# A change to a kernel

A Trainium2 kernel in raw Bass. Each change is traced through the code before it is run; then its result is given, and at the end why.

## The inputs

From the reference program:

~~~python
kernel_name = 'mk_gnn_resnorm_d4_gnn_r16_5b4d64'
~~~

The reference program's inputs, by name, type and shape:

~~~text
x: float32 [3125, 256]
src: int32 [100000]
dst: int32 [100000]
edge_attr_4: float32 [100000, 4]
edge_attr_8: float32 [100000, 8]
edge_weight: float32 [100000]
node_vec: float32 [3125]
L0_gnn_Wq: float32 [256, 256]
L0_gnn_bq: float32 [256]
L0_gnn_Wk: float32 [256, 256]
L0_gnn_bk: float32 [256]
L0_gnn_Wv: float32 [256, 256]
L0_gnn_bv: float32 [256]
L0_gnn_Wt: float32 [2, 8]
L0_gnn_bt: float32 [8]
L0_gnn_Wo: float32 [256, 256]
L0_gnn_bo: float32 [256]
L1_gnn_w1_s: float32 [64, 64]
L1_gnn_w1_v: float32 [64, 64]
L1_gnn_wsc_s: float32 [64, 64]
L1_gnn_wsc_v: float32 [64, 64]
L1_gnn_w2_s: float32 [128, 64]
L1_gnn_w2_v: float32 [128, 64]
L1_gnn_fc_w1: float32 [8, 64]
L1_gnn_fc_w2: float32 [64, 64]
L1_gnn_fc_w3: float32 [64, 256]
L1_gnn_g_s: float32 [64]
L1_gnn_g_v: float32 [64]
L2_gnn_Wq: float32 [256, 256]
L2_gnn_bq: float32 [256]
L2_gnn_Wk: float32 [256, 256]
L2_gnn_bk: float32 [256]
L2_gnn_Wv: float32 [256, 256]
L2_gnn_bv: float32 [256]
L2_gnn_Wo: float32 [256, 256]
L2_gnn_bo: float32 [256]
L3_gnn_W1: float32 [256, 256]
L3_gnn_b1: float32 [256]
L3_gnn_W2: float32 [256, 256]
L3_gnn_b2: float32 [256]
~~~

## The kernel

This version passes the check below. Parts that the changes do not touch are left out, as marked.

~~~python
from contextlib import ExitStack
import numpy as np
import concourse.bass as bass
from concourse import mybir
F32 = mybir.dt.float32
I32 = mybir.dt.int32
BF16 = mybir.dt.bfloat16
ALU = mybir.AluOpType
ACT = mybir.ActivationFunctionType
AX = mybir.AxisListType
P = 128
N_NODES = 3125
N_EDGES = 100000
D = 256
H = 8
DH = D // H
HC = DH + 1
AC = H * HC
# ... lines 19 to 23 left out
NB = NT + 1
PAD_KEY = NB * P - 1
Q = 4
ME = Q * P
NM = (E_PAD + NB * (ME - 1)) // ME
U = 4
NM += -NM % U
NMA = NM + 6
NEG = -1.0e30
LN_EPS = 1e-5
CREDIT = U
class Macro:
    def __init__(self, i, off, before=0, per=U):
        self.i, self.off, self.before, self.per = i, off, before, per
        self.u, self.v = off % per, off % 2
    def done(self, lag=0):
        return self.i * self.per + (self.off + 1 + CREDIT - lag + self.before)
    def turns(self, n, lag=0):
        return self.i * n + ((self.off // self.per + 1 - lag) * n + self.before // self.per * n)
    def index(self):
        return self.i * self.per + self.off
class Chain:
    def __init__(self, engine, sem):
        self.e, self.sem, self.n, self.i, self.per, self.at = engine, sem, 0, 0, 0, 0
    def __call__(self, ins):
        ins.then_inc(self.sem, 1)
        self.n += 1
        return self.n
    def wait(self, n=None):
        self.e.wait_ge(self.sem, self.i * self.per + (self.n if n is None else n))
    def enter(self, i, per):
        self.i, self.per, self.at = i, per, self.n
    def leave(self, times):
        assert self.n - self.at == self.per, (self.n - self.at, self.per)
        self.n = self.at + self.per * times
        self.i = self.per = 0
def top(ap):
    return ap.bitcast(BF16)[..., 1::2]
def bcast(ap, axis, shape):
    return ap.unsqueeze(axis).to_broadcast(shape)
def gnn_kernel(nc, io, out):
    ctx = ExitStack()
    with ctx:
        def sb(name, shape, dt=F32):
            return ctx.enter_context(nc.sbuf_tensor(name, shape, dt))
        def sem(name):
            return ctx.enter_context(nc.semaphore(name))
        def dram(name, shape, dt=F32):
            return nc.dram_tensor(name, shape, dt, kind="Internal").ap()
        WD, WS = 3, 16
        TT = NMA * Q
        recs = {"d": dram("rec_d", [P * TT, WD]), "s": dram("rec_s", [P * TT, WS])}
        kv0 = dram("kv0", [NB * P, 2 * D])
        y1 = dram("y1", [NB * P, D])
        kv2 = dram("kv2", [NB * P, 2 * D])
        x3 = dram("x3", [NB * P, D])
        iota = sb("iota", [P, P])
        iota26 = sb("iota26", [P, NB])
        pcol = sb("pcol", [P, 1])
        ident = sb("ident", [P, P])
        ones = sb("ones", [P, P])
        x_sb = sb("x_sb", [P, NB, D])
        qz = sb("qz", [P, NB, D])
        acc_raw = sb("acc", [P, NB, AC + D])
        qp = acc_raw[:, :, AC:AC + D].bitcast(BF16)
        m_run = sb("m_run", [P, NB, H])
        jmap = {"d": sb("jmap_d", [1, NMA], I32), "s": sb("jmap_s", [1, NMA], I32)}
        deg = sb("deg", [P, NB])
        rec = {"d": sb("rec_sb_d", [P, U, Q, WD + 1]), "s": sb("rec_sb_s", [P, U, Q, WS])}
        all_d = sb("all_d", [P, TT, WD])
        gat = sb("gat", [P, U, Q, 2 * D])
        oh = sb("oh", [P, U, Q, P])
        big = sb("big", [P, 4 * Q * D])
        work = sb("work", [P, 2432])
        tri = work[:, 0:P]
        small = sb("small", [P, 640])
        wts = sb("wts", [P, 3 * 2 * D])
        rows = sb("rows", [P, 3 * D])
        by_src = sb("by_src", [P, 3, EC + EC // (NM // U)])
        ps = ctx.enter_context(nc.psum_tensor("ps", [P, 8, 512], F32))
        sems = {}
        credits = []
        def S(name):
            if name not in sems:
                sems[name] = sem(name)
            return sems[name]
        T = nc.tensor
        V = nc.vector
        A = nc.scalar
        G = nc.gpsimd
        s_bar = sem("s_bar")
        the_vchain = Chain(None, S("c_vector"))
        def vchain(e):
            the_vchain.e = e
            return the_vchain
        bars = [0]
        programs = {k: [] for k in ("sync", "gpsimd", "scalar", "vector", "tensor")}
        def phase(**fns):
            bars[0] += 1
            meet = 5 * bars[0]
            for name, todo in programs.items():
                todo.append((fns.get(name), meet))
        ai = acc_raw[:, :, :].rearrange("p a b -> p (a b)")
        FREE = {"at": 0}
# ... lines 128 to 153 left out
        RH = 8
# ... lines 155 to 201 left out
        phase(sync=consts_sync, vector=consts_vector, gpsimd=consts_gpsimd)
# ... lines 203 to 293 left out
                def turn(i, at_i):
                    for h in range(2):
                        if at_i is not None:
                            e.wait_ge(slot_of[h], at_i * (16 * RH) + 16 * RH)
                        at = i * (2 * RH) + h * RH
                        for w, col in parts:
                            o = rr[:, h, :, w]
                            if w == 0:
                                o = o.bitcast(I32)
                            A.activation(o, col[:, bass.ds(at, RH)], ACT.Copy).then_inc(S("s_ring_d"), 1)
                        A.activation(pring[:, h * RH:(h + 1) * RH], pos_i[:, bass.ds(at, RH)], ACT.Copy)\
                            .then_inc(S("s_ring_d"), 1)
# ... lines 306 to 313 left out
                        e.sem_inc(S("s_gp"), 1)
# ... lines 315 to 352 left out
                e.sem_inc(S("s_gp"), 1)
# ... lines 354 to 368 left out
        phase(sync=load, vector=place, tensor=totals)
        fill_ring, scatter = write_by_dst()
        load, place, totals = sort("s")
        phase(sync=load, vector=place, tensor=totals, scalar=fill_ring, gpsimd=scatter)
# ... lines 373 to 375 left out
        def stages(tag, *names, credit=CREDIT):
            made = {}
            for n in names:
                made[n] = sem(f"{tag}_{n}")
                credits.append((made[n], credit))
            return made
# ... lines 382 to 389 left out
        def project(tag, n_chunks, zin, loads, groups, evac, out_dma=None, prepare=None, prep_ws=None):
# ... lines 391 to 398 left out
            def load(e):
                for dst_ap, src_ap in loads:
                    e.dma_start(dst_ap, src_ap).then_inc(s_w, 16)
                if out_dma is not None:
                    with e.Fori(0, NB // 2) as i:
                        for u in range(2):
                            m = Macro(i, u, before, 2)
                            at = e.snap(m.index())
# ... lines 407 to 418 left out
            def tensor(e):
                e.wait_ge(s_w, loaded)
                e.wait_ge(s_ready, ready)
                with e.Fori(0, NB // 2) as i:
                    for u in range(2):
# ... lines 424 to 426 left out
                        for c in range(n_chunks):
                            last = T.transpose(ps[:, u, c * P:(c + 1) * P], xs[:, u, c * P:(c + 1) * P],
# ... lines 429 to 432 left out
                        for b, c0, c1, terms in groups:
                            for n, (c, w) in enumerate(terms):
                                last = T.matmul(ps[:, 2 + 2 * u + b, c0:c1], xt[:, u, c * P:(c + 1) * P], w,
                                                start=(n == 0), stop=(n == len(terms) - 1))
                        last.then_inc(s["mm"], 1)
            def scalar(e):
                with e.Fori(0, NB // 2) as i:
                    for u in range(2):
                        m = Macro(i, u, before, 2)
                        e.wait_ge(s["turn"], m.done())
                        e.wait_ge(s["mm"], m.done(2))
                        A.activation(xt[:, u, 0:wide], ps[:, u, 0:wide], ACT.Copy).then_inc(s["xt"], 1)
            def vector(e):
                c = vchain(e)
                if prepare:
                    prepare(e, c)
                e.wait_ge(s_w, loaded)
                if prep_ws:
                    prep_ws(e, c)
                c.wait()
                e.sem_inc(s_ready, 1)
                with e.Fori(0, NB // 2) as i:
                    for u in range(2):
                        m = Macro(i, u, before, 2)
                        e.wait_ge(s["mm"], m.done())
                        if out_dma is not None:
                            e.wait_ge(s_out[u], Macro(i, u, kept, 2).turns(16, 1) + 1)
                        evac(e, m, ps[:, 2 + 2 * u:4 + 2 * u, :], stage[:, u, :]).then_inc(s["evac"], 1)
# ... lines 461 to 474 left out
        def layernorm(tag, before=None, after=None, roots=()):
# ... lines 476 to 501 left out
            def scalar(e):
                for n, t in enumerate(todo):
                    e.wait_ge(s_act[0], n + 1)
                    A.activation(t, t, ACT.Sqrt).then_inc(s_act[1], 1)
            return vector, scalar
        def macro_loops(ahead, first, body, after=None, start=0, side=None):
# ... lines 508 to 525 left out
        def attention(L, k, table):
# ... lines 527 to 529 left out
            if not timed:
                s_hm, s_hr = sem(f"a{L}_hm"), sem(f"a{L}_hr")
                credits.append((s_hr, 3))
            s_rec = [sem(f"a{L}_rec{u}") for u in range(U)]
            s_gat = [sem(f"a{L}_gat{u}") for u in range(U)]
            s_go = sem(f"a{L}_go")
            cB = sem(f"a{L}_cB")
# ... lines 537 to 539 left out
            acc = acc_raw[:, :, 0:AC]
            r_sb = rec[k]
            oht = xs
            prod = big[:, 0:Q * D].rearrange("p (q c) -> p q c", q=Q)
            pvb = big[:, Q * D:Q * D + 2 * Q * AC].rearrange("p (u q c) -> p u q c", u=2, q=Q)
            col = lambda a, n: small[:, a:a + n]
            v4 = lambda a: a.rearrange("p (q h) -> p q h", q=Q)
            td, ab, sg, ln = (col(a, 4) for a in (0, 4, 8, 12))
            sc, t1, t2, sm = (col(a, 32) for a in (32, 64, 96, 128))
            ff = [col(a, 8) for a in (184, 416)]
            mq, mn, dd, mx = (col(a, 8) for a in (160, 168, 176, 192))
# ... lines 551 to 554 left out
            s3 = small[:, 288:336].bitcast(BF16)
            st3 = small[:, 336:400].bitcast(BF16)
            nh = [work[:, c:c + 256].bitcast(BF16) for c in (2048, 1024)]
            sel = small[:, 400:416].bitcast(BF16)
            bigI = work[:, 2304:2368].bitcast(BF16)
            identb = work[:, 2368:2432].bitcast(BF16)
            w0, w1, bt4 = rows[:, 0:8], rows[:, 8:16], rows[:, 16:48]
            bank7 = ps[:, 7, :]
            psQ = [ps[:, 1 + 2 * v * timed:3 + 2 * v * timed, :].rearrange("p b c -> p (b c)")
                   for v in range(2)]
            psO = [ps[:, 5 + v if timed else 3, 0:AC] for v in range(2)]
# ... lines 566 to 568 left out
            turned = ps[:, 0, 0:Q * P // 2].bitcast(BF16)
            q_lag, o_lag = (2, 2) if timed else (1, 1)
            r = recs["s"].rearrange("(p m q) w -> m p (q w)", p=P, q=Q)
            def record(e, m):
                at = e.snap(m.index() * Q)
# ... lines 574 to 582 left out
            def sync_a(e, m):
                at = e.snap(m.index())
# ... lines 585 to 601 left out
            def pool_a(e, m):
                have_record(e, m)
                e.wait_ge(s["pv"], m.done(U))
                e.sem_inc(S("s_gp"), 1)
                for q in range(Q):
                    e.indirect_dma_start(
                        out=gat[:, m.u, q, :], out_offset=None, in_=table,
                        in_offset=bass.IndirectOffsetOnAxis(ap=r_sb[:, m.u, q, 0:1].bitcast(I32), axis=0),
                    ).then_inc(s_gat[m.u], 16)
            def pool(e):
# ... lines 612 to 614 left out
                else:
                    def turn(e, M):
                        pool_a(e, M(AHEAD))
                        e.wait_ge(s_gat[M(0).u], M(0).turns(64))
                        weight_values(e, M(0), G)
                    macro_loops(AHEAD, pool_a, turn, start=START)(e)
            def transposes(e, m):
                e.wait_ge(s["oh"], m.done())
                e.wait_ge(s["oht"], m.done(1))
                for q in range(Q):
                    last = T.transpose(turned[:, q * P:(q + 1) * P], top(oh[:, m.u, q, :]), identb)
                last.then_inc(s["tr"], 1)
            def queries(e, m, some=range(Q), j=None):
                j = bucket(e, m) if j is None else j
                if some[0] == 0:
                    e.wait_ge(s["oht"], m.done())
                    e.wait_ge(s["prod"], m.done(q_lag))
                for q in some:
                    o = top(oht[:, m.v, q * P:(q + 1) * P])
                    to = psQ[m.v][:, q * D:(q + 1) * D]
                    T.matmul(to, o, qp[:, bass.ds(j, 1), 0:D], start=True, stop=False)
                    T.matmul(to, o, qp[:, bass.ds(j, 1), D:2 * D], start=False, stop=False)
                    last = T.matmul(to, o, top(qz[:, bass.ds(j, 1), :]), start=False, stop=True)
                if some[-1] == Q - 1:
                    last.then_inc(s["qx"], 1)
            def node_times(e, m):
# ... lines 641 to 644 left out
                for q in range(Q):
                    last = T.matmul(times[:, q, :], top(oht[:, m.v, q * P:(q + 1) * P]), tp[:, bass.ds(j, 1), :],
                                    start=True, stop=True)
                last.then_inc(s["tx"], 1)
            def maxima(e, m, z=None, ahead=None):
# ... lines 650 to 656 left out
                else:
# ... lines 658 to 667 left out
                    for q in range(Q):
                        last = T.matmul(bank7[:, 152 + q * H:160 + q * H], oht[:, m.v, q * P:(q + 1) * P], mn,
                                        start=True, stop=True)
                    last.then_inc(s["me"], 1)
            def sums(e, m, some=range(Q)):
                if some[0] == 0:
                    e.wait_ge(s["p"], m.done())
                    e.wait_ge(s["pv"], m.done())
                    e.wait_ge(s["flush"], m.done(o_lag))
                for q in some:
                    last = T.matmul(psO[m.v], oh[:, m.u, q, :], pvb[:, m.v, q, :], start=(q == 0), stop=(q == Q - 1))
                if some[-1] == Q - 1:
                    last.then_inc(s["sum"], 1)
            def node_scores(h, b, v):
                for q in range(Q):
                    c = q * H + h
                    T.matmul(ps[:, b, q * P:(q + 1) * P], sel[0:96, c:c + 1].to_broadcast([96, P]),
                             st3[0:96, :], start=(q == 0), stop=False)
                T.matmul(ps[:, b, :], bigI, nh[v], start=False, stop=True).then_inc(s_hm, 1)
            def tensor(e):
# ... lines 688 to 704 left out
                def turn(e, M):
                    if timed:
                        maxima(e, M(1), M(0))
                        sums(e, M(0), range(2, 3))
                        transposes(e, M(3))
                        sums(e, M(0), range(3, Q))
                        node_times(e, M(3))
                        queries(e, M(3))
                    else:
                        maxima(e, M(1), ahead=M(2))
                        transposes(e, M(3))
                        sums(e, M(0))
# ... lines 717 to 729 left out
            def act(e, m):
# ... lines 731 to 735 left out
                A.activation(pvb[:, m.v, :, :].rearrange("p q (h c) -> p q h c", c=HC)[:, :, :, DH],
                             v4(sm), ACT.Exp).then_inc(s["p"], 1)
                A.activation(ff[m.v], dd, ACT.Exp).then_inc(s["ef"], 1)
            def scalar(e):
                e.wait_ge(s_go, 1)
# ... lines 741 to 755 left out
                def turn(e, M):
                    if timed:
                        preload(e, M(1))
                        evac(e, M(3))
                        act(e, M(1))
                        record(e, M(1 + U))
                        log_times(e, M(2))
                    else:
                        act(e, M(1))
                        evac(e, M(3))
                macro_loops(0, None, turn, start=START, side=side.get("scalar"))(e)
            def one_hot(e, m, q):
                if q == 0:
                    have_record(e, m)
                    e.wait_ge(s["sum"], m.done(U))
                ins = V.tensor_scalar(oh[:, m.u, q, :], iota[:, :], r_sb[:, m.u, q, 1:2], None, ALU.is_equal)
                if q == Q - 1:
                    ins.then_inc(s["oh"], 1)
            def bucket(e, m):
                return e.value_load(jmap[k][0:1, bass.ds(m.index(), 1)], min_val=0, max_val=NB - 1)
# ... lines 776 to 798 left out
            def score_timed(c, e, a, z, nxt, b, y):
                e.wait_ge(s["qx"], a.done())
# ... lines 801 to 804 left out
                e.wait_ge(s["prod"], a.done())
# ... lines 806 to 817 left out
                V.tensor_reduce(mq, sc.rearrange("p (q h) -> p h q", q=Q), AX.X, ALU.max).then_inc(s["mq"], 1)
                if y:
                    add_sums(c, e, y, jy, k_fl)
                ja = bucket(e, a)
# ... lines 822 to 828 left out
                V.tensor_scalar(dg, ident[0:H, 0:H], mr, None, ALU.mult).then_inc(s["dg"], 1)
# ... lines 830 to 832 left out
                mj = m_run[:, bass.ds(ja, 1), :]
# ... lines 834 to 838 left out
                k_dd = c(V.tensor_tensor(dd, mj, mn, ALU.subtract))
                next(more)
                c.wait(k_dd)
                V.tensor_scalar(mj, mn, 1.0, None, ALU.mult).then_inc(s["f"], 1)
                next(more)
            def score_plain(c, e, a, _z, nxt, _b, y):
                e.wait_ge(s["qx"], a.done())
                multiply(e, a)
                jy = bucket(e, y) if y else None
                e.wait_ge(s["prod"], a.done())
# ... lines 849 to 860 left out
                V.tensor_tensor(s3[:, 64:96], r1, s3[:, 32:64], ALU.subtract).then_inc(s["s3"], 1)
                ja = bucket(e, a)
                if y:
                    k_fl = rescale(c, e, y, jy)
                for h in range(H):
                    e.wait_ge(s_hm, a.i * (U * H) + (a.off * H + h + 1))
                    V.tensor_reduce(mx[:, h:h + 1], ps[:, 4 + h % 3, :], AX.X, ALU.max)\
                        .then_inc(s_hr, 1)
                mj = m_run[:, bass.ds(ja, 1), :]
                e.wait_ge(s_hr, a.i * (U * H) + (a.off * H + H + 3))
                V.tensor_tensor(mn, mj, mx, ALU.max).then_inc(s["mq"], 1)
                if y:
                    add_sums(c, e, y, jy, k_fl)
                e.wait_ge(s["mq"], a.done())
                k_dd = c(V.tensor_tensor(dd, mj, mn, ALU.subtract))
                e.wait_ge(s["me"], a.done())
                c(V.tensor_tensor(v4(sm), v4(sc), v4(bank7[:, 152:184]), ALU.subtract))
                c.wait(k_dd)
                V.tensor_scalar(mj, mn, 1.0, None, ALU.mult).then_inc(s["f"], 1)
            def multiply(e, m):
                e.wait_ge(s_gat[m.u], m.turns(64))
                V.tensor_tensor(prod, psQ[m.v].rearrange("p (q c) -> p q c", q=Q), gat[:, m.u, :, 0:D],
                                ALU.mult).then_inc(s["prod"], 1)
            def weight_values(e, m, engine=V):
                e.wait_ge(s["p"], m.done())
                pw = pvb[:, m.v, :, :].rearrange("p q (h c) -> p q h c", c=HC)
                gv = gat[:, m.u, :, D:2 * D].rearrange("p q (h c) -> p q h c", c=DH)
                engine.tensor_tensor(pw[:, :, :, 0:DH], gv, pw[:, :, :, DH:HC].to_broadcast([P, Q, H, DH]),
                                ALU.mult).then_inc(s["pv"], 1)
            def rescale(c, e, m, j):
                aj = acc[:, bass.ds(j, 1), :].rearrange("p a (h c) -> p (a h) c", c=HC)
                e.wait_ge(s["ef"], m.done())
                e.wait_ge(s["flush"], m.done(1))
                return c(V.tensor_tensor(aj, aj, bcast(ff[m.v], 2, [P, H, HC]), ALU.mult))
            def add_sums(c, e, m, j, k_fl):
                aj = acc[:, bass.ds(j, 1), :].rearrange("p a (h c) -> p (a h) c", c=HC)
                c.wait(k_fl)
                e.wait_ge(s["sum"], m.done())
                V.tensor_tensor(aj, aj, psO[m.v].rearrange("p (h c) -> p h c", c=HC), ALU.add).then_inc(s["flush"], 1)
            def dve(e):
# ... lines 901 to 911 left out
                if timed:
                    e.sem_inc(S("c_nv"), 1)
                    c(V.memset(wts[:, :], 0.0))
                    e.wait_ge(S("s_wt"), 16 * 8)
                    left = small[:, 0:NB]
                    c(V.tensor_copy(tp[:, :, 0], deg[:, :]))
                    c.wait()
                    c(V.tensor_tensor(left, deg[:, :], tp[:, :, 0], ALU.subtract))
                    c.wait()
                    c(V.tensor_copy(tp[:, :, 1], left))
                    c.wait()
                    c(V.tensor_tensor(tp[:, :, 2], left, tp[:, :, 1], ALU.subtract))
                else:
                    c(V.tensor_scalar(bigI, ident[:, :], NEG, None, ALU.mult))
                    for b in range(3):
                        c(V.tensor_copy(sel[32 * b:32 * b + 32, :], ident[32 * b:32 * b + 32, 32 * b:32 * b + 32]))
                c.wait()
                e.sem_inc(s_go, 1)
                score = score_timed if timed else score_plain
                cc = Chain(e, cB)
                for m in range(AHEAD - 1):
                    for q in range(Q):
                        one_hot(e, Macro(0, m), q)
                if timed:
                    for _ in times_1(cc, e, Macro(0, 0)):
                        pass
                score(cc, e, Macro(0, 0), None, Macro(0, AHEAD - 1), Macro(0, 1), None)
                if START:
                    score(cc, e, Macro(0, 1), Macro(0, 0), Macro(0, 3), Macro(0, 2), None)
                first = cc.n
                per = cc_per[L]
                def turn(e, M):
                    c = Chain(e, cB)
                    z = M(START)
                    c.n = first + (z.off - START) * per
                    c.enter(z.i, U * per)
                    score(c, e, M(1 + START), z, M(AHEAD + START), M(2 + START), M(START - 1))
                    assert c.n - c.at == per, (L, c.n - c.at)
# ... lines 950 to 955 stand in the diff
        def qkv(tag, L, table):
            loads = []
            for n, x in enumerate("qkv"):
                loads.append((wk[:, :, n * D:(n + 1) * D], halves(io[f"L{L}_gnn_W{x}"])))
                loads.append((rows[:, n * D:(n + 1) * D], row_bcast(io[f"L{L}_gnn_b{x}"])))
            groups = [(0, 0, D, [(c, wk[:, c, 0:D]) for c in range(2)]),
                      (1, 0, 2 * D, [(c, wk[:, c, D:3 * D]) for c in range(2)])]
            def evac(e, m, pp, st):
                V.tensor_tensor(qz[:, bass.ds(m.index(), 1), :], pp[:, 0, 0:D], rows[:, 0:D], ALU.add)
                return V.tensor_tensor(st, pp[:, 1, :], rows[:, D:3 * D], ALU.add)
            project(tag, 2, x_sb, loads, groups, evac, store_rows(table, 2 * D))
        def add_to_x(e, m, pp, st):
            xj = x_sb[:, bass.ds(m.index(), 1), :]
            return V.tensor_tensor(xj, xj, pp[:, 0, 0:D], ALU.add)
        def out_proj(tag, L, prepare=None):
            def prep(e, c):
                if prepare:
                    prepare(e, c)
            def bias(e, c):
                c(V.tensor_tensor(x_sb[:, :, :], x_sb[:, :, :], bcast(rows[:, 0:D], 1, [P, NB, D]), ALU.add))
            loads = [(wk[:, :, 0:D], halves(io[f"L{L}_gnn_Wo"])), (rows[:, 0:D], row_bcast(io[f"L{L}_gnn_bo"]))]
            project(tag, 2, qz, loads, [(0, 0, D, [(c, wk[:, c, 0:D]) for c in range(2)])], add_to_x,
                    prepare=prep, prep_ws=bias)
        acc4 = acc_raw[:, :, 0:AC].rearrange("p j (h c) -> p j h c", c=HC)
        qz4 = qz[:, :, :].rearrange("p j (h c) -> p j h c", c=DH)
        def softmax_over_edges():
            gmax = small[:, 0:H]
            F = big[:, 0:NT * H]
            Fv = F.rearrange("p (j h) -> p j h", h=H)
            den = big[:, NT * H:2 * NT * H].rearrange("p (j h) -> p j h", h=H)
            part = small[:, 8:16]
            rz = small[:, 16:24]
            def vector(e):
                c = vchain(e)
                c(V.tensor_reduce(gmax, m_run[:, 0:NT, :].rearrange("p j h -> p h j"), AX.X, ALU.max))
                c.wait()
                V.tensor_tensor(Fv, m_run[:, 0:NT, :], bcast(gmax, 1, [P, NT, H]), ALU.subtract).then_inc(S("n0_f"), 1)
# ... lines 993 to 995 left out
                V.tensor_reduce(part, den.rearrange("p j h -> p h j"), AX.X, ALU.add).then_inc(S("n0_f"), 1)
# ... lines 997 to 1006 left out
            def scalar(e):
                e.wait_ge(S("n0_f"), 1)
                A.activation(F, F, ACT.Exp).then_inc(S("n0_e"), 1)
            def tensor(e):
                e.wait_ge(S("n0_f"), 2)
                T.matmul(ps[:, 7, 0:H], ones[:, :], part, start=True, stop=True).then_inc(S("n0_z"), 1)
# ... lines 1013 to 1018 left out
        phase(vector=v_ln, scalar=a_ln)
        INV_SQRT3 = 3.0 ** -0.5
        y_scale = MUL ** -0.5
        def layer1():
# ... lines 1023 to 1025 left out
            w_zero = sem("p1_zero")
# ... lines 1027 to 1044 left out
            def clear(e):
                V.memset(wts[:, 0:4 * P], 0.0).then_inc(w_zero, 1)
# ... lines 1047 to 1050 left out
            s_rec = [sem(f"e1_rec{u}") for u in range(U)]
            s_gat = [sem(f"e1_gat{u}") for u in range(U)]
            cB = sem("e1_cB")
            r_sb = rec["s"]
# ... lines 1055 to 1057 left out
            at = work[0:8, 0:512]
# ... lines 1059 to 1070 left out
            acc = acc_raw[:, :, 0:2 * D]
            def sync_a(e, m):
                i = e.snap(m.index())
                e.wait_ge(s["msg"], m.done(U))
                r = recs["s"].rearrange("(p m q) w -> m p (q w)", p=P, q=Q)
                e.dma_start(r_sb[:, m.u, :, :].rearrange("p q w -> p (q w)"),
                            r[bass.ds(i, 1)].rearrange("a p c -> p (a c)")).then_inc(s_rec[m.u], 16)
# ... lines 1078 to 1081 left out
            def pool_a(e, m):
                e.wait_ge(s_rec[m.u], m.turns(16))
                e.wait_ge(s["msg"], m.done(U))
                e.sem_inc(S("s_gp"), 1)
                for q in range(Q):
                    e.indirect_dma_start(
                        out=rows_y[m.u][:, q, :], out_offset=None, in_=y1,
                        in_offset=bass.IndirectOffsetOnAxis(ap=r_sb[:, m.u, q, 0:1].bitcast(I32), axis=0),
                    ).then_inc(s_gat[m.u], 16)
            def transposes(e, m):
                e.wait_ge(s_rec[m.u], m.turns(16))
                e.wait_ge(s["g2"], m.done(1))
                for q in range(Q):
                    last = T.transpose(ps[0:8, 0, q * P:(q + 1) * P], r_sb[:, m.u, q, 6:14], ident[:, :])
                last.then_inc(s["tr"], 1)
            def layer_1(e, m):
                e.wait_ge(s["at"], m.done())
                e.wait_ge(s["g1"], m.done(1))
                T.matmul(ps[0:64, 1, :], fc1, at, start=True, stop=True).then_inc(s["h1"], 1)
            def layer_2(e, m):
                e.wait_ge(s["g1"], m.done())
                e.wait_ge(s["g2"], m.done(1))
                e.sem_inc(S("s_pe"), 1)
                T.matmul(ps[0:64, 0, :], fc2, h1, start=True, stop=True).then_inc(s["h2"], 1)
            def layer_3(e, m):
                e.wait_ge(s["g2"], m.done())
                e.wait_ge(s["wr"], m.done(1))
                for q in range(Q):
                    last = T.matmul(psW[:, q].rearrange("p k n -> p (k n)"), h2[:, q * P:(q + 1) * P], fc3,
                                    start=True, stop=True)
                last.then_inc(s["w"], 1)
            def sums(e, m, q):
                if q == 0:
                    e.wait_ge(s["oh"], m.done())
                    e.wait_ge(s["msg"], m.done())
                    e.wait_ge(s["flush"], m.done(2))
                T.matmul(psDeg[m.v], top(oh[:, m.u, q, :]), top(ones[:, 0:1]), start=(q == 0), stop=(q == Q - 1))
                ins = T.matmul(ps[:, 5 + m.v, :], oh[:, m.u, q, :],
                               msg[m.v][:, q].rearrange("p c h n -> p (c h n)"),
                               start=(q == 0), stop=(q == Q - 1))
                if q == Q - 1:
                    ins.then_inc(s["sum"], 1)
            def tensor(e):
                e.wait_ge(S("e1_fc"), 48)
                e.wait_ge(S("e1_go"), 1)
                for m in range(2):
                    for part in (transposes, layer_1, layer_2, layer_3):
                        part(e, Macro(0, m))
                def turn(e, M):
                    transposes(e, M(2))
                    sums(e, M(0), 0)
                    layer_1(e, M(2))
                    sums(e, M(0), 1)
                    layer_2(e, M(2))
                    sums(e, M(0), 2)
                    sums(e, M(0), 3)
                    layer_3(e, M(2))
                macro_loops(0, None, turn)(e)
            def act(e, m):
                e.wait_ge(s["tr"], m.done())
                e.wait_ge(s["h1"], m.done(1))
                A.activation(at, ps[0:8, 0, :], ACT.Copy).then_inc(s["at"], 1)
                e.wait_ge(s["h1"], m.done())
                e.wait_ge(s["h2"], m.done(1))
                A.activation(h1, ps[0:64, 1, :], ACT.Silu, scale=8.0 ** -0.5).then_inc(s["g1"], 1)
                e.wait_ge(s["h2"], m.done())
                e.wait_ge(s["w"], m.done(1))
                A.activation(h2, ps[0:64, 0, :], ACT.Silu, scale=MUL ** -0.5).then_inc(s["g2"], 1)
                e.wait_ge(s["w"], m.done())
                e.wait_ge(s["wr"], m.done(1))
                for q in range(Q):
                    last = A.activation(wac[:, q], psW[:, q, 0:3:2, :], ACT.Copy, scale=r_sb[:, m.u, q, 2:3])
                last.then_inc(s["wac"], 1)
            def one_hot(e, m, q):
                if q == 0:
                    e.wait_ge(s_rec[m.u], m.turns(16))
                    e.wait_ge(s["sum"], m.done(U))
                ins = V.tensor_scalar(oh[:, m.u, q, :], iota[:, :], r_sb[:, m.u, q, 1:2], None, ALU.is_equal)
                if q == Q - 1:
                    ins.then_inc(s["oh"], 1)
            def messages(c, e, m, nxt):
# ... lines 1163 to 1167 left out
                e.wait_ge(s_gat[m.u], m.turns(64))
# ... lines 1169 to 1177 left out
                e.wait_ge(s["sum"], m.done(2))
# ... lines 1179 to 1188 left out
            def add_sums(c, e, m):
                j = e.value_load(jmap["s"][0:1, bass.ds(m.index(), 1)], min_val=0, max_val=NB - 1)
                e.wait_ge(s["flush"], m.done(1))
                e.wait_ge(s["sum"], m.done())
                dj, aj = deg[:, bass.ds(j, 1)], acc[:, bass.ds(j, 1), :]
                V.tensor_tensor(dj, dj, psDeg[m.v], ALU.add)
                V.tensor_tensor(aj, aj, ps[:, 5 + m.v, :], ALU.add).then_inc(s["flush"], 1)
            def dve(e):
# ... lines 1197 to 1200 left out
                e.sem_inc(S("e1_go"), 1)
# ... lines 1202 to 1204 left out
                cc = Chain(e, cB)
                messages(cc, e, Macro(0, 0), Macro(0, 2))
                per = cc.n
                def turn(e, M):
                    c = Chain(e, cB)
                    c.n = per * M(1).off
                    c.enter(M(1).i, U * per)
                    messages(c, e, M(1), M(3))
                    assert c.n - c.at == per
                    add_sums(c, e, M(0))
# ... lines 1215 to 1218 left out
            s_act = (sem("o1_go"), sem("o1_root"))
            def scale(e):
# ... lines 1221 to 1223 left out
                e.sem_inc(s_act[0], 1)
# ... lines 1225 to 1229 left out
            def root(e):
                e.wait_ge(s_act[0], 1)
                A.activation(deg[:, :], deg[:, :], ACT.Sqrt).then_inc(s_act[1], 1)
# ... lines 1233 to 1244 left out
            def rms(e, c, s_act):
# ... lines 1246 to 1250 left out
                c(V.tensor_reduce(st_[:, NB:2 * NB], sq[:, :, MUL:D], AX.X, ALU.add))
                c.wait()
                c(V.tensor_scalar(st_[:, NB:2 * NB], st_[:, NB:2 * NB], 1.0 / 3.0, None, ALU.mult))
                c.wait()
                rstd(e, c, s_act, 1, st_, 1.0 / MUL, tmp_)
                zs = qz[:, :, 0:MUL]
                zv = qz[:, :, MUL:D]
                c(V.tensor_tensor(zs, zs, bcast(st_[:, 0:NB], 2, [P, NB, MUL]), ALU.mult))
                c(V.tensor_tensor(zv, zv, bcast(st_[:, NB:2 * NB], 2, [P, NB, 3 * MUL]), ALU.mult))
                c.wait()
                c(V.tensor_tensor(zs, zs, bcast(rows[:, 0:MUL], 1, [P, NB, MUL]), ALU.mult))
                for d in range(3):
                    zd = qz[:, :, (d + 1) * MUL:(d + 2) * MUL]
                    c(V.tensor_tensor(zd, zd, bcast(rows[:, MUL:2 * MUL], 1, [P, NB, MUL]), ALU.mult))
                c.wait()
                xs_ = x_sb[:, :, 0:MUL]
                c(V.tensor_tensor(xs_, xs_, zs, ALU.add))
                for d in range(3):
                    xd = x_sb[:, :, MUL + d::3]
                    c(V.tensor_tensor(xd, xd, qz[:, :, (d + 1) * MUL:(d + 2) * MUL], ALU.add))
                c.wait()
                return 1
            v1_, a1_ = layernorm("l1", before=rms, roots=[small[:, 192:192 + 2 * NB]])
            phase(vector=v1_, scalar=a1_)
        layer1()
        def softmax_by_node(e, c):
            den = acc4[:, :, :, DH]
            c(V.tensor_scalar(den, den, 1e-30, None, ALU.max))
            c.wait()
            c(V.reciprocal(big[:, 0:NB * H].rearrange("p (j h) -> p j h", h=H), den))
            c.wait()
            rden = big[:, 0:NB * H].rearrange("p (j h) -> p j h", h=H)
            for h in range(H):
                c(V.tensor_tensor(qz4[:, :, h, :], acc4[:, :, h, 0:DH], bcast(rden[:, :, h], 2, [P, NB, DH]),
                                  ALU.mult))
# ... lines 1286 to 1292 stand in the diff
        def layer3():
            s = stages("e3", "rec", "oh", "sum", "flush")
            s_gat = [sem(f"e3_gat{u}") for u in range(U)]
            r_sb = rec["d"]
            acc = acc_raw[:, :, 0:D]
            def record(e, m):
                at = e.snap(m.index() * Q)
                e.wait_ge(s["sum"], m.done(U))
                A.activation(r_sb[:, m.u, :, 0:WD], all_d[:, bass.ds(at, Q), :], ACT.Copy).then_inc(s["rec"], 1)
            def sync(e):
                e.dma_start(x3.rearrange("(j p) c -> p j c", p=P), x_sb[:, :, :]).then_inc(S("e3_x"), 16)
                e.wait_ge(S("e3_x"), 16)
            def pool_a(e, m):
                e.wait_ge(s["rec"], m.done())
                e.wait_ge(s["sum"], m.done(U))
                e.sem_inc(S("s_gp"), 1)
                for q in range(Q):
                    e.indirect_dma_start(
                        out=gat[:, m.u, q, 0:D], out_offset=None, in_=x3,
                        in_offset=bass.IndirectOffsetOnAxis(ap=r_sb[:, m.u, q, 0:1].bitcast(I32), axis=0),
                    ).then_inc(s_gat[m.u], 16)
            def pool(e):
                e.wait_ge(S("e3_x"), 16)
                macro_loops(3, pool_a, lambda e, M: pool_a(e, M(3)))(e)
            def pe(e, m):
                e.wait_ge(s["oh"], m.done())
                e.wait_ge(s_gat[m.u], m.turns(64))
                e.wait_ge(s["flush"], m.done(2))
                for q in range(Q):
                    last = T.matmul(ps[:, 5 + m.v, 0:D], oh[:, m.u, q, :], gat[:, m.u, q, 0:D],
                                    start=(q == 0), stop=(q == Q - 1))
                last.then_inc(s["sum"], 1)
            def tensor(e):
                macro_loops(0, None, lambda e, M: pe(e, M(0)))(e)
            def dve_a(e, m):
                e.wait_ge(s["rec"], m.done())
                e.wait_ge(s["sum"], m.done(U))
                for q in range(Q):
                    last = V.tensor_scalar(oh[:, m.u, q, :], iota[:, :], r_sb[:, m.u, q, 1:2],
                                           r_sb[:, m.u, q, 2:3], ALU.is_equal, ALU.mult)
                last.then_inc(s["oh"], 1)
            def dve_b(e, m):
                j = e.value_load(jmap["d"][0:1, bass.ds(m.index(), 1)], min_val=0, max_val=NB - 1)
                e.wait_ge(s["flush"], m.done(1))
                e.wait_ge(s["sum"], m.done())
                aj = acc[:, bass.ds(j, 1), :]
                V.tensor_tensor(aj, aj, ps[:, 5 + m.v, 0:D], ALU.add).then_inc(s["flush"], 1)
            def dve(e):
                V.memset(acc, 0.0).then_inc(S("e3_z"), 1)
# ... lines 1342 to 1354 left out
            def bias(e, c):
# ... lines 1356 to 1362 left out
            def normalize(e, c, s_act):
# ... lines 1364 to 1371 left out
                e.sem_inc(s_act[0], 1)
# ... lines 1373 to 1400 left out
        def _(e):
            for counter, start in credits:
                e.sem_inc(counter, start)
# ... lines 1404 to 1449 left out
~~~

## The check

Each version is built for the chip and then run in the instruction-level simulator with its race detector on. The run must end, and the outputs must be finite and agree with the reference within bounds. A version can fail by a data race, a semaphore race, a deadlock, NaN or inf, wrong values, a read of memory that it has not written, or a refusal by the build. The simulator fills memory that was never written with NaN and refuses most reads of bytes that still belong to an earlier tile.

## Change 1, to the kernel above

~~~diff
--- before.py
+++ after.py
@@ -950,6 +950,264 @@
                 macro_loops(0, None, turn)(e)
             phase(sync=sync, gpsimd=pool, scalar=scalar, tensor=tensor, vector=dve)
         cc_per = {0: 16, 2: 7}
+        def attention_by_node(table):
+            s = stages("a2", "far", "oh", "tr", "oht", "qx", "prod", "s3", "st", "sp", "mq", "me", "f", "ef", "p",
+                       "pv", "sum", "rs", "flush")
+            s_hm, s_hr = sem("a2_hm"), sem("a2_hr")
+            credits.append((s_hr, 3))
+            s_rec = [sem(f"a2_rec{u}") for u in range(U)]
+            s_gat = [sem(f"a2_gat{u}") for u in range(U)]
+            s_go = sem("a2_go")
+            cB = sem("a2_cB")
+            PAIRS = H // 2
+            acc = acc_raw[:, :, 0:AC]
+            r_sb = rec["s"]
+            oht = [work[:, u * 512:(u + 1) * 512] for u in range(U)]
+            nh = [wts[:, u * 256:(u + 1) * 256].bitcast(BF16) for u in range(U)]
+            st3 = [wts[0:24, 1024 + v * 256:1280 + v * 256].bitcast(BF16) for v in range(2)]
+            prod = big[:, 0:Q * D].rearrange("p (q c) -> p q c", q=Q)
+            pvb = big[:, Q * D:Q * D + 2 * Q * AC].rearrange("p (u q c) -> p u q c", u=2, q=Q)
+            away = big[:, 3136:3648].rearrange("p (q n) -> p q n", q=Q)
+            col = lambda a, n: small[:, a:a + n]
+            v4 = lambda a: a.rearrange("p (q h) -> p q h", q=Q)
+            s3 = [col(v * 96, 96).rearrange("p (q k h) -> p q k h", q=Q, k=3) for v in range(U)]
+            sm = col(384, 32)
+            mn, dd, mx = col(416, 8), col(424, 8), col(432, 8)
+            ff = [col(440 + 8 * v, 8) for v in range(2)]
+            sel = col(456, 4).bitcast(BF16)
+            sel_f = col(464, 8)
+            bigI = work[:, 2304:2368].bitcast(BF16)
+            identb = work[:, 2368:2432].bitcast(BF16)
+            turned = ps[:, 0, 0:256].bitcast(BF16)
+            scores = ps[0:24, 0, 256:512].bitcast(BF16)
+            psQ = ps[:, 1:3, :].rearrange("p b c -> p (b c)")
+            psH = [ps[:, 3 + 2 * v:5 + 2 * v, :] for v in range(2)]
+            psO = ps[:, 7, 0:AC]
+            at_edge = ps[:, 7, 288:288 + Q * H]
+            r = recs["s"].rearrange("(p m q) w -> m p (q w)", p=P, q=Q)
+            def load_record(e, m):
+                at = e.snap(m.index())
+                e.wait_ge(s["prod"], m.done(U))
+                e.dma_start(r_sb[:, m.u, :, :].rearrange("p q w -> p (q w)"),
+                            r[bass.ds(at, 1)].rearrange("a p c -> p (a c)")).then_inc(s_rec[m.u], 16)
+            sync = macro_loops(U, load_record, lambda e, M: load_record(e, M(U)), start=1)
+            def gather(e, m):
+                e.wait_ge(s_rec[m.u], m.turns(16))
+                e.wait_ge(s["pv"], m.done(U))
+                e.sem_inc(S("s_gp"), 1)
+                for q in range(Q):
+                    e.indirect_dma_start(
+                        out=gat[:, m.u, q, :], out_offset=None, in_=table,
+                        in_offset=bass.IndirectOffsetOnAxis(ap=r_sb[:, m.u, q, 0:1].bitcast(I32), axis=0),
+                    ).then_inc(s_gat[m.u], 16)
+            def weight_values(e, m):
+                e.wait_ge(s_gat[m.u], m.turns(64))
+                e.wait_ge(s["p"], m.done())
+                pw = pvb[:, m.v, :, :].rearrange("p q (h c) -> p q h c", c=HC)
+                gv = gat[:, m.u, :, D:2 * D].rearrange("p q (h c) -> p q h c", c=DH)
+                G.tensor_tensor(pw[:, :, :, 0:DH], gv, pw[:, :, :, DH:HC].to_broadcast([P, Q, H, DH]),
+                                ALU.mult).then_inc(s["pv"], 1)
+            def pool_turn(e, M):
+                weight_values(e, M(0))
+                gather(e, M(U))
+            pool = macro_loops(U, gather, pool_turn, start=1)
+            def bucket(e, m):
+                return e.value_load(jmap["s"][0:1, bass.ds(m.index(), 1)], min_val=0, max_val=NB - 1)
+            def turn_one_hots(e, m):
+                e.wait_ge(s["oh"], m.done())
+                e.wait_ge(s["oht"], m.done(1))
+                e.wait_ge(s["sp"], m.done(2))
+                for q in range(Q):
+                    last = T.transpose(turned[:, q * P:(q + 1) * P], top(oh[:, m.u, q, :]), identb)
+                last.then_inc(s["tr"], 1)
+            def queries(e, m):
+                j = bucket(e, m)
+                e.wait_ge(s["oht"], m.done())
+                e.wait_ge(s["prod"], m.done(1))
+                for q in range(Q):
+                    o = top(oht[m.u][:, q * P:(q + 1) * P])
+                    to = psQ[:, q * D:(q + 1) * D]
+                    T.matmul(to, o, qp[:, bass.ds(j, 1), 0:D], start=True, stop=False)
+                    T.matmul(to, o, qp[:, bass.ds(j, 1), D:2 * D], start=False, stop=False)
+                    last = T.matmul(to, o, top(qz[:, bass.ds(j, 1), :]), start=False, stop=True)
+                last.then_inc(s["qx"], 1)
+            def turn_scores(e, m):
+                e.wait_ge(s["s3"], m.done())
+                e.wait_ge(s["oht"], m.done(-1))
+                for q in range(Q):
+                    last = T.transpose(scores[:, q * P:(q + 1) * P],
+                                       top(s3[m.u][:, q].rearrange("p k h -> p (k h)")), identb)
+                last.then_inc(s["st"], 1)
+            def node_scores(e, m, pair):
+                if pair == 0:
+                    e.wait_ge(s["sp"], m.done())
+                e.wait_ge(s_hr, m.i * (U * PAIRS) + (m.off * PAIRS + pair + 2))
+                to = psH[pair % 2]
+                for n in range(2):
+                    T.matmul(to[:, n, :], bigI, nh[m.u], start=True, stop=False)
+                for n in range(2):
+                    h = 2 * pair + n
+                    last = T.matmul(to[:, n, :], sel[0:24, h:h + 1].to_broadcast([24, P]), st3[m.v],
+                                    start=False, stop=True)
+                last.then_inc(s_hm, 1)
+            def maxima_at_edges(e, m):
+                e.wait_ge(s["mq"], m.done())
+                for q in range(Q):
+                    last = T.matmul(at_edge[:, q * H:(q + 1) * H], oht[m.u][:, q * P:(q + 1) * P], mn,
+                                    start=True, stop=True)
+                last.then_inc(s["me"], 1)
+            def sums(e, m, some):
+                if some[0] == 0:
+                    e.wait_ge(s["pv"], m.done())
+                    e.wait_ge(s["flush"], m.done(1))
+                for q in some:
+                    last = T.matmul(psO, oh[:, m.u, q, :], pvb[:, m.v, q, :], start=(q == 0), stop=(q == Q - 1))
+                if some[-1] == Q - 1:
+                    last.then_inc(s["sum"], 1)
+            def tensor_turn(e, M, start=False):
+                a, z = M(0), M(-1)
+                node_scores(e, a, 2)
+                if not start:
+                    sums(e, z, range(2))
+                node_scores(e, a, 3)
+                if not start:
+                    sums(e, z, range(2, Q))
+                maxima_at_edges(e, a)
+                turn_one_hots(e, M(3))
+                node_scores(e, M(1), 0)
+                node_scores(e, M(1), 1)
+                turn_scores(e, M(2))
+                queries(e, M(3))
+            def tensor(e):
+                m = [Macro(0, n) for n in range(3)]
+                e.wait_ge(s_go, 1)
+                turn_one_hots(e, m[0])
+                queries(e, m[0])
+                turn_one_hots(e, m[1])
+                turn_scores(e, m[0])
+                queries(e, m[1])
+                turn_one_hots(e, m[2])
+                turn_scores(e, m[1])
+                queries(e, m[2])
+                node_scores(e, m[0], 0)
+                node_scores(e, m[0], 1)
+                tensor_turn(e, lambda lag: Macro(0, lag), start=True)
+                macro_loops(0, None, lambda e, M: tensor_turn(e, lambda lag: M(1 + lag)))(e)
+            def one_hots(e, m):
+                e.wait_ge(s_rec[m.u], m.turns(16))
+                e.wait_ge(s["sum"], m.done(U))
+                for q in range(Q):
+                    last = A.activation(away[:, q, :], iota[:, :], ACT.Abs, scale=-1.0, bias=r_sb[:, m.u, q, 1:2])
+                last.then_inc(s["far"], 1)
+                e.wait_ge(s["far"], m.done())
+                A.activation(oh[:, m.u, :, :], away, ACT.Relu, scale=-1.0, bias=1.0).then_inc(s["oh"], 1)
+            def keep_one_hots(e, m):
+                e.wait_ge(s["tr"], m.done())
+                A.activation(nh[m.u], turned, ACT.Identity, scale=-1.0, bias=1.0)
+                A.activation(oht[m.u], turned, ACT.Copy).then_inc(s["oht"], 1)
+            def keep_scores(e, m):
+                e.wait_ge(s["st"], m.done())
+                A.activation(st3[m.v], scores, ACT.Copy).then_inc(s["sp"], 1)
+            def exponents(e, m):
+                e.wait_ge(s["f"], m.done())
+                e.wait_ge(s["sum"], m.done(2))
+                A.activation(pvb[:, m.v, :, :].rearrange("p q (h c) -> p q h c", c=HC)[:, :, :, DH],
+                             v4(sm), ACT.Exp).then_inc(s["p"], 1)
+                A.activation(ff[m.v], dd, ACT.Exp).then_inc(s["ef"], 1)
+            def scalar_turn(e, M):
+                one_hots(e, M(3))
+                exponents(e, M(0))
+                keep_one_hots(e, M(3))
+                keep_scores(e, M(2))
+            def scalar(e):
+                m = [Macro(0, n) for n in range(3)]
+                e.wait_ge(s_go, 1)
+                one_hots(e, m[0])
+                keep_one_hots(e, m[0])
+                one_hots(e, m[1])
+                keep_one_hots(e, m[1])
+                keep_scores(e, m[0])
+                one_hots(e, m[2])
+                keep_one_hots(e, m[2])
+                keep_scores(e, m[1])
+                macro_loops(0, None, scalar_turn, start=1)(e)
+            def multiply(e, m):
+                e.wait_ge(s_gat[m.u], m.turns(64))
+                e.wait_ge(s["qx"], m.done())
+                V.tensor_tensor(prod, psQ.rearrange("p (q c) -> p q c", q=Q), gat[:, m.u, :, 0:D],
+                                ALU.mult).then_inc(s["prod"], 1)
+            def split_scores(c, e, m):
+                t = s3[m.u]
+                e.wait_ge(s["prod"], m.done())
+                k = c(V.tensor_reduce(t[:, :, 0, :], prod.rearrange("p q (h c) -> p q h c", c=DH), AX.X, ALU.add))
+                c.wait(k)
+                k = c(V.tensor_tensor(t[:, :, 1, :], t[:, :, 0, :], top(t[:, :, 0, :]), ALU.subtract))
+                c.wait(k)
+                V.tensor_tensor(t[:, :, 2, :], t[:, :, 1, :], top(t[:, :, 1, :]), ALU.subtract).then_inc(s["s3"], 1)
+            def by_head(j):
+                return acc[:, bass.ds(j, 1), :].rearrange("p a (h c) -> p (a h) c", c=HC)
+            def rescale(e, m, j):
+                e.wait_ge(s["ef"], m.done())
+                e.wait_ge(s["flush"], m.done(1))
+                V.tensor_tensor(by_head(j), by_head(j), bcast(ff[m.v], 2, [P, H, HC]), ALU.mult)\
+                    .then_inc(s["rs"], 1)
+            def add_sums(e, m, j):
+                e.wait_ge(s["rs"], m.done())
+                e.wait_ge(s["sum"], m.done())
+                V.tensor_tensor(by_head(j), by_head(j), psO.rearrange("p (h c) -> p h c", c=HC), ALU.add)\
+                    .then_inc(s["flush"], 1)
+            def vector_turn(c, e, M, start=False):
+                a, z = M(0), M(-1)
+                ja = bucket(e, a)
+                jz = None if start else bucket(e, z)
+                mj = m_run[:, bass.ds(ja, 1), :]
+                for pair in range(PAIRS):
+                    e.wait_ge(s_hm, a.i * (U * PAIRS) + (a.off * PAIRS + pair + 1))
+                    V.tensor_reduce(mx[:, 2 * pair:2 * pair + 2], psH[pair % 2], AX.X, ALU.max).then_inc(s_hr, 1)
+                e.wait_ge(s_hr, a.i * (U * PAIRS) + (a.off * PAIRS + PAIRS + 3))
+                V.tensor_tensor(mn, mj, mx, ALU.max).then_inc(s["mq"], 1)
+                multiply(e, M(2))
+                e.wait_ge(s["mq"], a.done())
+                k_dd = c(V.tensor_tensor(dd, mj, mn, ALU.subtract))
+                e.wait_ge(s["me"], a.done())
+                c(V.tensor_tensor(v4(sm), s3[a.u][:, :, 0, :], v4(at_edge), ALU.subtract))
+                c.wait(k_dd)
+                V.tensor_scalar(mj, mn, 1.0, None, ALU.mult).then_inc(s["f"], 1)
+                split_scores(c, e, M(2))
+                if not start:
+                    add_sums(e, z, jz)
+                rescale(e, a, ja)
+            def vector(e):
+                c = vchain(e)
+                c(V.memset(acc, 0.0))
+                c(V.memset(m_run[:, :, :], NEG))
+                c(V.tensor_copy(identb, ident[:, :]))
+                c(V.tensor_scalar(bigI, ident[:, :], NEG, None, ALU.mult))
+                c(V.tensor_tensor(sel_f[0:24, :], ident[0:24, 0:8], ident[0:24, 8:16], ALU.add))
+                c(V.tensor_scalar(qz[:, :, :], qz[:, :, :], DH ** -0.5, None, ALU.mult))
+                c.wait()
+                c(V.tensor_tensor(sel[0:24, :], sel_f[0:24, :], ident[0:24, 16:24], ALU.add))
+                for part in range(2):
+                    c.wait()
+                    c(V.tensor_copy(qp[:, :, part * D:(part + 1) * D], qz[:, :, :]))
+                    c.wait()
+                    c(V.tensor_tensor(qz[:, :, :], qz[:, :, :], qp[:, :, part * D:(part + 1) * D], ALU.subtract))
+                c.wait()
+                e.sem_inc(s_go, 1)
+                cc = Chain(e, cB)
+                for n in range(2):
+                    multiply(e, Macro(0, n))
+                    split_scores(cc, e, Macro(0, n))
+                vector_turn(cc, e, lambda lag: Macro(0, lag), start=True)
+                first, per = cc.n, 4
+                def turn(e, M):
+                    c = Chain(e, cB)
+                    c.n = first + M(0).off * per
+                    c.enter(M(0).i, U * per)
+                    vector_turn(c, e, lambda lag: M(1 + lag))
+                    assert c.n - c.at == per
+                macro_loops(0, None, turn)(e)
+            phase(sync=sync, gpsimd=pool, scalar=scalar, tensor=tensor, vector=vector)
         wk = wts[:, :].rearrange("p (c n) -> p c n", c=2)
         def halves(w):
             return w.rearrange("(c p) n -> p c n", p=P)
@@ -1286,7 +1544,7 @@
             c.wait()
         def layer2():
             qkv("p2", 2, kv2)
-            attention(2, "s", kv2)
+            attention_by_node(kv2)
             out_proj("o2", 2, prepare=softmax_by_node)
             v, a = layernorm("l2")
             phase(vector=v, scalar=a)
~~~

### Trace

1. The hunks in order.
 - Hunk 1 adds `attention_by_node(table)`. It creates 18 stages with credit 4, `s_hm`, `s_hr` (credit 3), `s_rec`, `s_gat`, `s_go` and `cB`.
 - SBUF views: `oht` in `work` 0:2048; `nh` in `wts` 0:1024; `st3` in `wts` 1024:1536; `prod`, `pvb`, `away` in `big`; `s3` to `sel_f` in `small`.
 - PSUM: bank 0 `turned`/`scores`, 1-2 `psQ`, 3-6 `psH`, 7 `psO`/`at_edge`.
 - New programs for sync, pool, PE, ACT and DVE.
 - Hunk 2: `layer2` calls it in place of `attention(2, "s", kv2)`.

2. Do the views overlap or overrun? `big`: `prod` 0:1024, `pvb` 1024 + 2·4·264 = 3136, `away` 3136:3648, size 4096. `small`: `s3` 4·96 = 384, `sm` to 416, `mn`/`dd`/`mx` to 440, `ff` to 456, `sel` 456:460, `sel_f` 464:472, size 640. `work`: `oht` to 2048, `bigI` 2304, `identb` 2368. `wts` is 3·2·256 = 1536, exactly filled. The qkv weights in `wts` belong to an earlier phase. Nothing is allocated. Closed.

3. Turn counts. `macro_loops` is left out. In the old pool program `weight_values(e, M(0), G)` appears only in a loop with `start=START`, so macro 0 must be covered and `start` reads as extra leading turns. Under that reading scalar, pool and sync make NM+1 turns; tensor and vector make one by hand plus NM. All handle a = 0..NM. Highest indices: one-hots and queries NM+3, gathers and records NM+4. `NMA = NM + 6` holds these; the filling of the tail records is in lines left out.

4. Start-up, by wait. Credits make `done()` of macro n equal n+5, and lag 4 equal n+1.
 - PE: one-hots 0, queries 0, one-hots 1, scores 0 (waits `s3` 0 and `oht` 1), queries 1 (`prod` 0), one-hots 2 (`oht` 1, `sp` 0), scores 1, queries 2 (`prod` 1).
 - ACT: one-hot and keep 0, one-hot and keep 1, `keep_scores` 0, one-hot and keep 2, `keep_scores` 1.
 - DVE: multiply/split 0, then 1, each needing only `qx` and a gather among the first four.
 No cycle; `done(-1)` in `turn_scores` asks for keep m+1, which ACT issues before `keep_scores` m.

5. A middle turn a. PE: `node_scores` a,2 needs the reduce of a,0. `sums(z)` needs `pv(z)`, which comes from `p(z)` in ACT turn z, from `f(z)` in DVE turn z. `maxima` needs `mq(a)`. `turn_one_hots(a+3)` needs `oh(a+3)`: ACT issues it before `exponents(a)`, waiting only `sum(a-1)`, which precedes it on PE. `turn_scores(a+2)` needs `s3(a+2)`, made in DVE turn a after `me(a)` but before `add_sums(z)`. It also needs `oht(a+3)`, after `exponents(a)`, which needs `f(a)` and `sum(a-2)`. `queries(a+3)` needs `prod(a+2)`, same DVE turn. DVE `multiply(a+2)` needs `qx(a+2)`, PE turn a-1. Pool: `gather(a+4)` follows `weight_values(a)`, while DVE only wants gather a+2. Record a+4 waits `prod(a)`. Is there a loop? Every wait points to an earlier turn or an earlier place; closed.

6. The last turn, a = NM: `queries(NM+3)` waits `prod(NM+2)`, issued in DVE turn NM; `one_hots(NM+3)` waits `sum(NM-1)`, issued in PE turn NM; `rescale(NM)` waits `ef(NM)`. `sums(NM)` is never issued and nothing waits for it. `rescale(NM)` scales numerators and denominator alike.

7. Bank 0: can a transpose write while ACT reads the other half? The Trainium skill's PSUM page says two engines on one bank × quadrant collide even at disjoint columns. PE alternates: `turn_one_hots(m)` waits `oht` m-1 and `sp` m-2, `turn_scores(m)` waits `oht` m+1. When one-hots a+3 write, the last scores issued were a+1, evacuated under `sp` m-2; when scores a+2 write, keep a+3 has ended. Each write follows the preceding read.

8. Bank 7: `psO` and `at_edge` share it. `sums(z)` opens with start at q=0 and ends at q=3 before `maxima_at_edges(a)`, so that start cannot clear an open group. DVE reads `at_edge` of z before `f(z)` in its queue; `sums(z)` waits `pv(z)`, hence `f(z)`. Does `f` finishing imply the `sm` read finished? The PSUM page calls the VectorE queue strict FIFO, and ACT's read of `sm` leans on the same order. `maxima(a)` waits `mq(a)`, issued after `add_sums` of the previous turn; next `sums` waits `flush` lag 1.

9. Banks 3-6: for g = 4m+pair the wait is g+2 with credit 3, so g-1 reduces are done, up to g-2, the last user of that pair of banks. DVE's final wait 4a+7 means 4a+4 reduces, so `mx` is whole. Within a bank, `bigI` starts and `sel` accumulates. Banks 1-2: `queries` waits `prod` lag 1; each column group finishes before the next start.

10. Slot reuse. `oht`/`nh` slot m%4: `tr(m)` follows PE's `maxima` and `node_scores` of m-4. `st3[m%2]`: `st(m)` follows `node_scores(m-2, 3)`. `oh`: `sum` lag 4. `pvb`: `sum` lag 2. `s3`: split a+2 replaces a-2, whose transposes precede scores already reduced. `gat`: `pv` lag 4, behind `multiply` through `f` and `p`. `r_sb`: `prod` lag 4, which follows the gather and, through `qx`, the one-hot. `sm`, `dd`: `rescale` waited for `ef`.

11. DVE read-after-write. The VectorE page warns that the drain does not order these. `mx` uses the `s_hr` wait, `mn` `mq`, `prod` its own wait, both splits `c.wait(k)`, `acc` the `rs` and `flush` waits. `mj` from the previous turn: `rescale` waited `ef`, which followed `f`. ACT's `away` to `Relu` uses `far`. Chain: two splits of 2, then a turn of 4, give `first` = 8; each turn counts `dd`, `sm` and two split steps = 4, matching `per` and the assertion.

12. Values. `Relu(1-|r-iota|)` is the one-hot for whole numbers; `nh` is 1 minus its transpose. `sel` row k·8+h selects head h, matching the `(k h)` order, and the three tops sum to the score. Unfilled record slots have an empty one-hot, query 0 and a finite exponent that the zero one-hot removes.

13. Legality. Transposes write bf16 into bf16 PSUM views in aligned pairs; GpSimd's `tensor_tensor` touches only `pvb` and `gat`; DVE takes one PSUM input per instruction; `sel[0:24]` and `st3` both start at partition 0. Do `bias=1.0` immediates build? The ScalarE page allows immediates for scale and bias. A K=24 matmul after a K=128 one in one bank is a possible row-tile question, but both start at row 0 and PE matmuls finish in program order. No refusal shows.

14. No fault was found. The riskiest access is `maxima_at_edges` beside `psO` in bank 7, closed by its `mq` wait behind the earlier `flush`; next is bank 0, closed by `e.wait_ge(s["oht"], m.done(-1))`. Residual doubt lies in the unseen `macro_loops` and tail records. The forecast is a pass.

Verdict before the run: it passes the check (chance of passing: 80 in 100).

### Result

The version passed the check. It also gave the right result on a Trainium2 chip.

## Why change 1 passed

A near version failed with a data race:

~~~text
PsumBankConflict: PSUM bank conflict (core 0): PE WRITE(ps) and the earlier Activation READ(ps) both use PSUM bank 0, partitions 0-31, and nothing orders them: the earlier instruction is Activation instruction #4059 and engine PE is only synchronized with Activation instructions through #4057.
Prior Instruction I-2040 : ACT Activation out=[dt.float32@work_set+512:[[2432, 128], [1, 512]]] in=[dt.bfloat16@ps_set:[[8192, 128], [1, 512]], 0, 1, 0] func=ActivationFunctionType.Copy  update:S[a2_oht]++1
[cut]
~~~

From that version to this one (the hunks that bear on the fault; 4 others are left out):

~~~diff
--- before.py
+++ after.py
@@ -1017,4 +1017,5 @@
                 e.wait_ge(s["oh"], m.done())
                 e.wait_ge(s["oht"], m.done(1))
+                e.wait_ge(s["sp"], m.done(2))
                 for q in range(Q):
                     last = T.transpose(turned[:, q * P:(q + 1) * P], top(oh[:, m.u, q, :]), identb)
@@ -1033,8 +1034,8 @@
             def turn_scores(e, m):
                 e.wait_ge(s["s3"], m.done())
-                e.wait_ge(s["sp"], m.done(1))
+                e.wait_ge(s["oht"], m.done(-1))
                 for q in range(Q):
                     last = T.transpose(scores[:, q * P:(q + 1) * P],
-                                       top(s3[m.v][:, q].rearrange("p k h -> p (k h)")), identb)
+                                       top(s3[m.u][:, q].rearrange("p k h -> p (k h)")), identb)
                 last.then_inc(s["st"], 1)
             def node_scores(e, m, pair):
~~~

The place most easily broken is PSUM bank 0, where `turned` and `scores` occupy separate columns. PE writes one while ACT may still be reading the other. The PSUM page states the rule: two engines may not use one bank × quadrant at once, even at disjoint columns, so data dependencies alone are not enough.

The near version shows the hole. The prior access printed is the ACT Copy that updates `a2_oht`, which is the `turned` read in `keep_one_hots`. PE was synchronized with ACT only through #4057, and that Copy is #4059. The printed part of the message does not name the PE instruction. It is likely `turn_scores`, since `turn_one_hots` already waited `s["oht"]` at lag 1, while the near `turn_scores` waited only `s3` and `sp` at lag 1.

Here `turn_scores(m)` waits `e.wait_ge(s["oht"], m.done(-1))`. Scores a+2 follow the one-hots of a+3 on PE, so this wait covers the last read of `turned`. In the other direction `turn_one_hots` waits `e.wait_ge(s["sp"], m.done(2))`: one-hots a+3 wait for the evacuation of scores a+1, the last ones written. The two waits alternate and do not deadlock, because ACT issues `keep_one_hots(a+3)` before `keep_scores(a+2)`. The version passed in the simulator and was right on the chip.

The trace in hindsight. The forecast was right. Step 7 decided it: both directions on bank 0 were checked with the right lags, and step 14 named the `done(-1)` wait. Step 5 is false in one place: it says the one-hots of a+3 are "waiting only sum(a-1)", but `one_hots` also waits `s_rec[m.u]`. That record waits `prod(a-1)`, issued a turn or more earlier, so the absence of a cycle stands. Step 3, and the turn counts used in step 6, rested on the left-out `macro_loops`, with tail records unseen; the pass shows the program runs to its end with right values. Step 13's doubts about `bias=1.0` and the K=24 matmuls are settled by the build, the check and the chip run.

To carry over. When a change puts two transposed tiles in separate columns of one PSUM bank and another engine evacuates them, check that each PE write waits for the last read of the other tile as well as of its own.
